# A change to a kernel

A Trainium2 kernel in Tile. Each change is traced through the code before it is run; then its result is given, and at the end why.

## The kernel

This version passes the check below.

~~~python
from contextlib import ExitStack
import numpy as np
import concourse.bass as bass
import concourse.tile as tile
from concourse import mybir
from concourse._compat import with_exitstack
F32 = mybir.dt.float32
AF = mybir.ActivationFunctionType
ALU = mybir.AluOpType
PSUM = bass.MemoryType.PSUM
DRAM = bass.MemoryType.DRAM
H, W, C = 48, 48, 96
L = H * W
DH = 96
NS = 16
NK = 4
R = 6
NBC = 2 * NS + R
P = 128
SEG = 48
BLKS = [(0, 10), (10, 10), (20, 10), (30, 10), (40, 8)]
BMAX = 480
WMAX = BMAX + 1
NG = 8
ORDER = [(0, sg) for sg in range(4)] + [(1, sg) for sg in range(3, -1, -1)]
LOAD_BC = (2, 3, 6, 7)
LOAD_DD = (3, 4)
NBUF = 6
UP = 96
UG = 73
UR = 7
NM = 3
FAR = 1e30
CH = 96
ON_POOL = {1: 1, 3: 2, 5: 1, 7: 2}
DIRS_SS = [(False, False), (True, False), (False, True), (True, True)]
DIRS_L2 = [(False, False), (False, True), (True, False), (True, True)]
def seq(t, col):
    if len(t.shape) == 2:
        return t.rearrange("p (h w) -> p w h" if col else "p (h w) -> p h w", w=W)
    return t.rearrange("p a (h w) -> p a w h" if col else "p a (h w) -> p a h w", w=W)
def rows(t, n):
    return t[:, :n].rearrange("p (r s) -> p r s", s=SEG)
class Block:
    def __init__(self, job, k, blk, first, last, rev):
        self.job, self.k, self.blk, self.first, self.last, self.rev = job, k, blk, first, last, rev
        self.r0, self.nr = BLKS[blk]
        self.n = self.nr * SEG
    def columns(self, restart):
        self.m = self.n + (0 if restart else 1)
        self.col = None if restart else self.n if self.rev else 0
        at = 0 if restart or self.rev else 1
        self.at = slice(at, at + self.n)
@with_exitstack
def vss_stack_kernel(ctx: ExitStack, tc: tile.TileContext, i: dict, out: bass.AP):
    nc = tc.nc
    nb = i["x"].shape[0]
    ctx.enter_context(tc.manual_schedule())
    const = ctx.enter_context(tc.tile_pool(name="const", bufs=1))
    dram = ctx.enter_context(tc.tile_pool(name="dram", bufs=1, space=DRAM))
    small = ctx.enter_context(tc.tile_pool(name="small", bufs=1))
    def images(name):
        return [dram.tile([C, L], F32, tag=f"{name}{b}", name=f"{name}{b}") for b in range(nb)]
    x1, x2, x3 = images("x1"), images("x2"), images("x3")
    def weights(pool, names):
        w = {}
        for name in names:
            shape = list(i[name].shape)
            w[name] = pool.tile(shape, F32, tag=f"w_{name}", name=f"w_{name}")
            nc.sync.dma_start(w[name], i[name])
        return w
    wc = weights(const, ("gmat", "ident", "red"))
    eps5 = const.tile([P, 1], F32, tag="eps5", name="eps5")
    nc.gpsimd.memset(eps5, 1e-5)
    ones = const.tile([DH, 1], F32, tag="ones", name="ones")
    nc.gpsimd.memset(ones, 1.0 / (2 * DH))
    mean = const.tile([DH, DH], F32, tag="mean", name="mean")
    nc.gpsimd.memset(mean, 1.0 / (2 * DH))
    def negexp(a):
        nc.scalar.activation(a, a, AF.Exp)
        nc.scalar.mul(a, a, -1.0)
    def broadcast(pool, name):
        n = i[name].shape[1]
        t = pool.tile([DH, n], F32, tag=f"w_{name}", name=f"w_{name}")
        nc.sync.dma_start(t, i[name].to_broadcast([DH, n]))
        return t
    def group_norm(x, into, psum, behind=lambda step: step()):
        got = {}
        yield from norm_scale(x, got, psum, behind)
        for r0, nr in BLKS:
            nc.scalar.activation(into(r0, nr), x[:, r0:r0 + nr, :], AF.Identity, bias=got["shift"], scale=got["rs"])
            yield
    def norm_scale(x, got, psum, behind=lambda step: step()):
        def mean_of(v):
            def run():
                got["p"] = psum()
                nc.tensor.matmul(got["p"][:C, :1], lhsT=wc["gmat"], rhs=v, start=True, stop=True)
            behind(run)
        st = small.tile([C, 6, nc.vector.BN_STATS_DIM], F32, tag="st", name="st")
        for n in range(6):
            nc.vector.bn_stats(st[:, n, :], x[:, 8 * n:8 * n + 8, :])
            if n % 2:
                yield
        mv = small.tile([C, 2], F32, tag="mv", name="mv")
        nc.vector.bn_aggr(mv, st)
        yield
        mean_of(mv[:, 0:1])
        yield
        gm = small.tile([C, 1], F32, tag="gm", name="gm")
        nc.vector.tensor_copy(gm, got["p"][:C, :1])
        dev = small.tile([C, 1], F32, tag="dev", name="dev")
        nc.vector.tensor_sub(dev, mv[:, 0:1], gm)
        nc.vector.tensor_mul(dev, dev, dev)
        nc.vector.tensor_add(dev, dev, mv[:, 1:2])
        for _ in range(7):
            yield
        mean_of(dev)
        yield
        rs = small.tile([C, 1], F32, tag="rs", name="rs", bufs=2)
        nc.scalar.activation(rs, got["p"][:C, :1], AF.Sqrt, bias=eps5[:C])
        yield
        nc.vector.reciprocal(rs, rs)
        shift = small.tile([C, 1], F32, tag="shift", name="shift", bufs=2)
        nc.vector.scalar_tensor_tensor(shift, gm, -1.0, rs, ALU.mult, ALU.mult)
        got["rs"], got["shift"] = rs, shift
        yield
    def scans(dirs, restart, a, pools, ps, stage1, opening, done, side, tail):
        blocks = [Block(job, k, blk, n == 0, n == len(BLKS) - 1, dirs[k][1])
                  for job in range(nb) for k in range(NK)
                  for n, blk in enumerate(range(len(BLKS))[::-1 if dirs[k][1] else 1])]
        for b in blocks:
            b.columns(restart)
        turns = [(b, q) for b in blocks for q in range(NG // 2)]
        nt = len(turns)
        carry = pools["carry"].tile([P, 24], F32, tag="carry", name="carry")
        zero = pools["carry"].tile([P, 6], F32, tag="zero", name="zero")
        nc.gpsimd.memset(zero, 0.0)
        dbus, das, bps, bcs, ys = {}, {}, {}, {}, {}
        later, ends = {}, []
        free = {n: 0 for n in range(NBUF)}
        def load_dd(b, half):
            t = pools["dd"].tile([P, 3 * 2 * WMAX], F32, tag="dd", name="dd")
            nc.sync.dma_start(t[:, :6 * b.m], b.dd[half].unsqueeze(1).to_broadcast([32, 4, 6 * b.m]))
            b.got[half] = t[:, :6 * b.m].rearrange("p (g t m) -> p g t m", g=3, t=2)
        def load_bc(t):
            b, slot = blocks[t // NG], t % NG
            sg = ORDER[slot][1]
            other = t - slot + NG - 1 - slot
            n = min(free, key=lambda n: free[n])
            free[n] = other
            r = pools["bc"].tile([P, 2 * BMAX], F32, tag=f"bc{n}", name=f"bc{n}")
            rows4 = b.bcd[8 * sg:8 * sg + 8, :].rearrange("(s w) n -> s (w n)", w=2)
            nc.sync.dma_start(r[:, :2 * b.n], rows4.unsqueeze(0).to_broadcast([32, 4, 2 * b.n]))
            bcs[t] = bcs[other] = r[:, :2 * b.n].rearrange("p (w n) -> p w n", w=2)
        def copy_b(t):
            if t >= NG * len(blocks):
                return
            b, slot = blocks[t // NG], t % NG
            if slot == NG // 2:
                bps[t] = bps[t - 1]
                return
            bps[t] = ps("b", 1)
            nc.scalar.copy(bps[t][:, :b.n], bcs[t][:, 0, :b.n])
        def units(tile, b, lo, hi):
            return tile[:, lo * b.m:hi * b.m].rearrange("p (u m) -> p u m", m=b.m)
        def make_dbu(t, engine):
            if t >= NG * len(blocks):
                return
            b, slot = blocks[t // NG], t % NG
            if t // 2 not in dbus:
                dbus[t // 2] = pools["dbu"].tile([P, 6 * WMAX], F32, tag="dbu", name="dbu")
            cut = 3 - ON_POOL.get(slot, 0)
            lo, hi = (0, cut) if engine is nc.vector else (cut, 3)
            if lo == hi:
                return
            o = units(dbus[t // 2], b, 3 * (slot % 2) + lo, 3 * (slot % 2) + hi)[:, :, b.at]
            du = b.got[ORDER[slot][0]][:, lo:hi, 1, b.at]
            by = bps[t][:, :b.n] if engine is nc.vector else bcs[t][:, 0, :b.n]
            engine.tensor_mul(o, du, by.unsqueeze(1).to_broadcast([P, hi - lo, b.n]))
        def bring(t):
            if t >= nt or restart:
                return
            b, q = turns[t]
            o = units(dbus[t], b, 0, 6)[:, :, b.col]
            nc.scalar.copy(o, zero if b.first else carry[:, 6 * q:6 * q + 6])
        def make_da(t, pair):
            if t >= nt:
                return
            b, q = turns[t]
            da = ps("da", 2, 1024)
            das[t, pair] = da
            for u in (2 * pair, 2 * pair + 1):
                half, sg = ORDER[2 * q + u // 3]
                ci = half * 12 + sg * 3 + u % 3
                at = (u - 2 * pair) * b.m
                nc.scalar.activation(da[:, at:at + b.m], b.got[half][:, u % 3, 0, :], AF.Exp, scale=a[:, b.k, ci:ci + 1])
        def scan(t, pair):
            b, q = turns[t]
            da = das.pop((t, pair))[:, :2 * b.m]
            db = dbus[t][:, 2 * pair * b.m:(2 * pair + 2) * b.m]
            if b.rev:
                da, db = da[:, ::-1], db[:, ::-1]
            nc.vector.tensor_tensor_scan(db, da, db, 0.0, ALU.mult, ALU.add)
        def keep(t, sub):
            b, q = turns[t]
            if b.last or restart:
                return
            last = b.at.start if b.rev else b.at.stop - 1
            nc.scalar.copy(carry[:, 6 * q + 3 * sub:6 * q + 3 * sub + 3], units(dbus[t], b, 3 * sub, 3 * sub + 3)[:, :, last])
        def make_hc(t, sub):
            b, q = turns[t]
            n = b.n
            h = units(dbus[t], b, 3 * sub, 3 * sub + 3)[:, :, b.at]
            nc.gpsimd.tensor_mul(h, h, bcs.pop(2 * t + sub)[:, 1, :n].unsqueeze(1).to_broadcast([P, 3, n]))
        def finish(at):
            while ends:
                b, half = ends.pop()
                for n, step in done(b, half, ys.pop((b, half))):
                    later.setdefault(at + n, []).append(step)
        def reduce(t, sub):
            b, q = turns[t]
            n = b.n
            half, slot = q // 2, 2 * (q % 2) + sub
            if slot == 0:
                ys[b, half] = ps("y", 1)
                lhsT, rhs = opening(b, half)
                nc.tensor.matmul(ys[b, half][:DH, :n], lhsT=lhsT, rhs=rhs, start=True, stop=False)
            y = ys[b, half]
            hc = units(dbus[t], b, 3 * sub, 3 * sub + 3)
            for g in range(3):
                nc.tensor.matmul(y[32 * g:32 * g + 32, :n], lhsT=wc["red"], rhs=hc[:, g, b.at], start=False, stop=(slot == 3))
            if slot == 3:
                ends.append((b, half))
            if sub == 1:
                dbus.pop(t)
        steps = {}
        def plan(b, at):
            b.got = {}
            sources(b, pools)
            for n, step in stage1(b).items():
                steps.setdefault(at + n, []).append(step)
        def run(t):
            for step in steps.pop(t, []):
                step()
        for n, b in enumerate(blocks[:2]):
            plan(b, NG * (n - 2))
        for t in range(-2 * NG, 0):
            run(t)
        for half in range(2):
            load_dd(blocks[0], half)
        for t in range(4):
            load_bc(t)
        for n in range(2):
            copy_b(n)
            make_dbu(n, nc.vector)
            make_dbu(n, nc.gpsimd)
        copy_b(2)
        bring(0)
        make_da(0, 0)
        beside = None
        def aside(at):
            for step in later.pop(at, []):
                step()
            nblk, slot = at // NG + 1, at % NG
            if nblk < len(blocks):
                if slot in LOAD_BC:
                    load_bc(NG * nblk + LOAD_BC.index(slot))
                if slot in LOAD_DD:
                    load_dd(blocks[nblk], LOAD_DD.index(slot))
            next(beside, None)
            run(at)
            while tail:
                tail.pop(0)()
        for t, (b, q) in enumerate(turns):
            at, nblk = 2 * t, t // (NG // 2)
            if q == 0:
                if nblk + 2 < len(blocks):
                    plan(blocks[nblk + 2], at)
                if b.k == 0 and b.first:
                    beside = side(b.job)
            scan(t, 0)
            if t > 0:
                keep(t - 1, 1)
                make_hc(t - 1, 1)
            make_dbu(at + 2, nc.vector)
            make_da(t, 1)
            make_dbu(at + 3, nc.gpsimd)
            if t > 0:
                reduce(t - 1, 0)
            scan(t, 1)
            make_da(t, 2)
            copy_b(at + 3)
            make_dbu(at + 3, nc.vector)
            aside(at)
            keep(t, 0)
            make_hc(t, 0)
            make_da(t + 1, 0)
            if t > 0:
                reduce(t - 1, 1)
            scan(t, 2)
            copy_b(at + 4)
            bring(t + 1)
            finish(at + 1)
            aside(at + 1)
            if q == NG // 2 - 1 and b.k == NK - 1 and b.last:
                for _ in beside:
                    while tail:
                        tail.pop(0)()
        keep(nt - 1, 1)
        make_hc(nt - 1, 1)
        for sub in range(2):
            reduce(nt - 1, sub)
        finish(2 * nt)
        while later:
            for step in later.pop(min(later)):
                step()
    def scan_pools(stack):
        def pool(name, bufs, **kw):
            return stack.enter_context(tc.tile_pool(name=name, bufs=bufs, **kw))
        ps = pool("ps", 1, space=PSUM)
        def psum(tag, bufs, n=512):
            return ps.tile([P, n], F32, tag=tag, name=f"ps_{tag}", bufs=bufs)
        pools = {"dd": pool("dd", 3), "bc": pool("bc", 1), "dbu": pool("dbu", 4),
                 "carry": pool("carry", 1), "dds": pool("dds", 1), "bcl": pool("bcl", 1),
                 "dr": pool("dr", 4, space=DRAM)}
        return pools, psum
    def sources(b, pools):
        b.dd = [pools["dr"].tile([32, 6 * b.m], F32, tag=f"dd{half}_{b.n}", name=f"dd{half}") for half in range(2)]
        b.bcd = pools["dr"].tile([2 * NS, b.n], F32, tag=f"bcd_{b.n}", name="bcd")
    def store_dd(b, half):
        nc.sync.dma_start(b.dd[half].rearrange("j (g m) -> g j m", g=3), b.dds[:, half, :2 * b.m])
    def sizes(b, half):
        t = b.dds[:, half]
        return [t[:, n * b.m:(n + 1) * b.m][:, b.at] for n in range(2)]
    def make_du(b, half, u):
        n = b.n
        dt, du = sizes(b, half)
        nc.gpsimd.tensor_mul(rows(du, n), rows(dt, n), u)
        if b.col is None:
            at = SEG - 1 if b.rev else 0
            nc.gpsimd.memset(rows(dt, n)[:, :, at:at + 1], FAR)
        else:
            nc.gpsimd.memset(b.dds[:, half, :2 * b.m].rearrange("p (t m) -> p t m", t=2)[:, :, b.col:b.col + 1], FAR)
    def ss2d(l, xin, xout, b0=0):
        stack = ExitStack()
        pools, ps = scan_pools(stack)
        def pool(name, bufs, **kw):
            return stack.enter_context(tc.tile_pool(name=name, bufs=bufs, **kw))
        wt, big, zp, lnp, xio = pool("wt", 1), pool("big", 3), pool("z", 1), pool("ln", 2), pool("xio", 2)
        zdr = pool("zdr", 3, space=DRAM)
        w = weights(wt, [f"{l}_{n}" for n in ("in", "cb", "xp", "dtb", "a", "d", "nw", "nb", "out")])
        dtw = wt.tile([NBC, NK, 2, DH], F32, tag="dtw", name="dtw")
        nc.sync.dma_start(dtw[2 * NS:], i[f"{l}_dtw"])
        a = w[f"{l}_a"]
        negexp(a)
        dsum = wt.tile([DH, 2], F32, tag="dsum", name="dsum")
        nc.vector.tensor_reduce(dsum, w[f"{l}_d"], mybir.AxisListType.X, ALU.add)
        dskip = wt.tile([DH, 2, DH], F32, tag="dskip", name="dskip")
        for half in range(2):
            nc.scalar.activation(dskip[:, half, :], wc["ident"], AF.Identity, scale=dsum[:, half:half + 1])
        taps = broadcast(wt, f"{l}_cw").rearrange("p (t e) -> p t e", t=9)
        nc.vector.tensor_mul(taps, taps, w[f"{l}_in"][:, :2 * DH].unsqueeze(1).to_broadcast([DH, 9, 2 * DH]))
        wnb = wt.tile([DH, 2, C], F32, tag="wnb", name="wnb")
        for half in range(2):
            nc.scalar.activation(wnb[:, half, :], w[f"{l}_out"][:, half, :], AF.Identity, scale=w[f"{l}_nb"][:, half:half + 1])
        xpad = wt.tile([C, H + 2, W + 2], F32, tag="xpad", name="xpad")
        nc.gpsimd.memset(xpad, 0.0)
        us, yss, zs = {}, {}, {}
        def side_psum():
            return ps("side", 1)
        def front(b):
            x = xpad[:, 1:1 + H, 1:1 + W]
            yield from group_norm(x, lambda r0, nr: xpad[:, 1 + r0:1 + r0 + nr, 1:1 + W], side_psum)
        def load_x(b):
            nc.sync.dma_start(xpad[:, 1:1 + H, 1:1 + W], seq(xin[b], False))
        def conv(b):
            us[b] = big.tile([DH, 2, L], F32, tag="big", name="u")
            zs[b] = zdr.tile([DH, 2, L], F32, tag="z", name="zd")
            for r0, nr in BLKS:
                n = nr * SEG
                for half in range(2):
                    pu = side_psum()
                    for slot in range(7):
                        for tap in ((0,), (1, 2), (3,), (4, 5), (6,), (7, 8), ())[slot]:
                            dy, dx = tap // 3, tap % 3
                            nc.tensor.matmul(pu[:DH, :n], lhsT=taps[:, tap, half * DH:(half + 1) * DH],
                                             rhs=xpad[:, r0 + dy:r0 + dy + nr, dx:dx + W],
                                             start=(tap == 0), stop=(tap == 8))
                        if slot == 6:
                            pz = ps("s1", 1)
                            nc.tensor.matmul(pz[:DH, :n], lhsT=w[f"{l}_in"][:, (2 + half) * DH:(3 + half) * DH],
                                             rhs=xpad[:, 1 + r0:1 + r0 + nr, 1:1 + W], start=True, stop=True)
                        yield
                    s = slice(r0 * W, r0 * W + n)
                    nc.scalar.activation(us[b][:, half, s], pu[:DH, :n], AF.Silu, bias=w[f"{l}_cb"][:, half:half + 1])
                    z = zp.tile([DH, BMAX], F32, tag="z", name="z")
                    nc.scalar.activation(z[:, :n], pz[:DH, :n], AF.Silu)
                    yield
                    nc.sync.dma_start(zs[b][:, half, s], z[:, :n])
        def post(b):
            y = yss[b]
            var = small.tile([CH, L // CH], F32, tag="var", name="var")
            for r0, nr in BLKS:
                n = nr * SEG
                s = slice(r0 * W, r0 * W + n)
                pm = side_psum()
                for half in range(2):
                    nc.tensor.matmul(pm[:DH, :n], lhsT=mean, rhs=y[:, half, s], start=(half == 0), stop=(half == 1))
                yield
                yc = y[:, :, s]
                nc.vector.tensor_sub(yc, yc, pm[:DH, :n].unsqueeze(1).to_broadcast([DH, 2, n]))
                yield
                sq = lnp.tile([DH, 2, BMAX], F32, tag="sq", name="sq", bufs=1)
                nc.scalar.activation(sq[:, :, :n], yc, AF.Square)
                yield
                pv = side_psum()
                for c in range(n // CH):
                    for half in range(2):
                        nc.tensor.matmul(pv[:CH, c:c + 1], lhsT=sq[:, half, c * CH:(c + 1) * CH], rhs=ones,
                                         start=(half == 0), stop=(half == 1))
                yield
                nc.vector.tensor_copy(var[:, r0 * W // CH:(r0 * W + n) // CH], pv[:CH, :n // CH])
                yield
            nc.scalar.activation(var, var, AF.Sqrt, bias=eps5[:CH])
            yield
            nc.vector.reciprocal(var, var)
            yield
            for r0, nr in BLKS:
                n = nr * SEG
                s = slice(r0 * W, r0 * W + n)
                z = lnp.tile([DH, 2, BMAX], F32, tag="zin", name="zin", bufs=1)
                nc.sync.dma_start(z[:, :, :n], zs[b][:, :, s])
                xi = xio.tile([C, BMAX], F32, tag="xi", name="xi")
                nc.sync.dma_start(xi[:, :n], xin[b][:, s])
                pr = side_psum()
                for c in range(n // CH):
                    at = r0 * W // CH + c
                    nc.tensor.matmul(pr[:DH, c * CH:(c + 1) * CH], lhsT=var[:, at:at + 1].to_broadcast([CH, DH]),
                                     rhs=wc["ident"], start=True, stop=True)
                yield
                for half in range(2):
                    nc.vector.scalar_tensor_tensor(y[:, half, s], y[:, half, s], w[f"{l}_nw"][:, half:half + 1], pr[:DH, :n],
                                                   ALU.mult, ALU.mult)
                yield
                nc.gpsimd.tensor_mul(y[:, :, s], y[:, :, s], z[:, :, :n])
                po = side_psum()
                for half in range(2):
                    nc.tensor.matmul(po[:C, :n], lhsT=wnb[:, half, :], rhs=z[:, half, :n], start=(half == 0), stop=False)
                yield
                for half in range(2):
                    nc.tensor.matmul(po[:C, :n], lhsT=w[f"{l}_out"][:, half, :], rhs=y[:, half, s],
                                     start=False, stop=(half == 1))
                yield
                nc.vector.tensor_add(xi[:, :n], xi[:, :n], po[:C, :n])
                yield
                nc.sync.dma_start(xout[b][:, s], xi[:, :n])
        def side(job):
            used = 0
            more = job + 1 < nb
            if more:
                load_x(job + 1)
            if job > 0:
                for _ in range(3):
                    used += 1
                    yield
                for _ in post(job - 1):
                    used += 1
                    yield
            if more:
                for _ in front(job + 1):
                    used += 1
                    yield
                while used < 10 * NG:
                    used += 1
                    yield
                yield from conv(job + 1)
        def stage1(b):
            n = b.n
            u = seq(us[b.job], dirs[b.k][0])[:, :, b.r0:b.r0 + b.nr, :]
            got = {}
            def raw(half):
                got["p"] = ps("s1", 1)
                nc.tensor.matmul(got["p"][:DH, :n], lhsT=dtw[2 * NS:, b.k, half, :], rhs=b.bcl[2 * NS:, :n],
                                 start=True, stop=True)
            def biased(half):
                nc.scalar.activation(sizes(b, half)[0], got["p"][:DH, :n], AF.Identity,
                                     bias=w[f"{l}_dtb"][:, b.k, half:half + 1])
            def s0():
                got["p"] = ps("s1", 1)
                for half in range(2):
                    nc.tensor.matmul(got["p"][:NBC, :n], lhsT=w[f"{l}_xp"][:, b.k, half, :], rhs=u[:, half],
                                     start=(half == 0), stop=(half == 1))
            def s1():
                b.bcl = pools["bcl"].tile([NBC, BMAX], F32, tag="bcl", name="bcl")
                nc.scalar.copy(b.bcl[:, :n], got["p"][:NBC, :n])
            def s3():
                nc.sync.dma_start(b.bcd, b.bcl[:2 * NS, :n])
                b.dds = pools["dds"].tile([DH, 2, 2 * WMAX], F32, tag="dds", name="dds")
                biased(0)
            def s5():
                biased(1)
                both = b.dds[:, :, b.at]
                nc.scalar.activation(both, both, AF.Softplus)
            def du(half):
                return lambda: make_du(b, half, u[:, half])
            def store(half):
                return lambda: store_dd(b, half)
            return {0: s0, 1: s1, 2: lambda: raw(0), 3: s3, 4: lambda: raw(1), 5: s5, 6: du(0), 7: du(1),
                    NG + 1: store(0), NG + 2: store(1)}
        def so_far(b, half):
            if b.job not in yss:
                yss[b.job] = big.tile([DH, 2, L], F32, tag="big", name="ysum")
            return seq(yss[b.job][:, half], dirs[b.k][0])[:, b.r0:b.r0 + b.nr, :]
        def opening(b, half):
            if b.k == 0:
                return dskip[:, half, :], us[b.job][:, half, b.r0 * W:b.r0 * W + b.n]
            return wc["ident"], so_far(b, half)
        def done(b, half, y):
            nc.scalar.copy(so_far(b, half), rows(y[:DH], b.n))
            return []
        dirs = DIRS_SS
        load_x(0)
        for _ in front(0):
            pass
        for _ in conv(0):
            pass
        scans(dirs, False, a, pools, ps, stage1, opening, done, side, [])
        for _ in post(nb - 1):
            pass
        stack.close()
    def lines(xin, xout):
        stack = ExitStack()
        pools, ps = scan_pools(stack)
        def pool(name, bufs, **kw):
            return stack.enter_context(tc.tile_pool(name=name, bufs=bufs, **kw))
        wt, xpool, up, gp = pool("wt", 1), pool("x", 2), pool("u", 3), pool("gated", 1)
        w = weights(wt, [f"l2_{n}" for n in ("inz", "cb", "xp", "dtb", "a", "d", "outb")])
        dtw = wt.tile([NBC, NK, 2, DH], F32, tag="dtw", name="dtw")
        nc.sync.dma_start(dtw[2 * NS:], i["l2_dtw"])
        a = w["l2_a"]
        negexp(a)
        taps = broadcast(wt, "l2_cw").rearrange("p (k t e) -> p k t e", k=NK, t=4)
        diag = wt.tile([DH, NK, 2, DH], F32, tag="diag", name="diag")
        wo = wt.tile([DH, NK, 2, C], F32, tag="wo", name="wo")
        wl = {}
        for name in ("l2_outpt", "l2_out", "l2_inu"):
            shape = i[name].shape
            t = pools["dbu"].tile([P, 6 * WMAX], F32, tag="dbu", name="dbu")
            t = t[:shape[0], :int(np.prod(shape[1:]))]
            nc.sync.dma_start(t, i[name].rearrange("p k h c -> p (k h c)" if len(shape) == 4 else "p k c -> p (k c)"))
            wl[name] = t.rearrange("p (k h c) -> p k h c" if len(shape) == 4 else "p (k c) -> p k c",
                                   **dict(zip("kh", shape[1:-1])))
        for k in range(NK):
            nc.vector.tensor_mul(taps[:, k], taps[:, k], wl["l2_inu"][:, k].unsqueeze(1).to_broadcast([DH, 4, 2 * DH]))
            for half in range(2):
                nc.scalar.activation(diag[:, k, half, :], wc["ident"], AF.Identity, scale=w["l2_d"][:, k, half:half + 1])
                p = ps("s1", 2)
                nc.tensor.matmul(p[:DH, :C], lhsT=wl["l2_outpt"][:, k, half, :], rhs=wl["l2_out"][:, k, :],
                                 start=True, stop=True)
                nc.scalar.copy(wo[:, k, half, :], p[:DH, :C])
        pad, step = 3, W + 3
        xpads = []
        for n in range(2):
            t = wt.tile([C, (H + 2 * pad) * step + 2 * pad], F32, tag=f"xpad{n}", name=f"xpad{n}")
            nc.gpsimd.memset(t, 0.0)
            xpads.append(t)
        xs = {}
        def shift(t, dy, dx):
            at = (pad + dy) * step + pad + dx
            return t[:, at:at + H * step].rearrange("p (h w) -> p h w", w=step)[:, :, :W]
        def load_x(b):
            xs[b] = xpool.tile([C, L], F32, tag="x", name="x")
            nc.sync.dma_start(xs[b], xin[b])
        def front(b, behind=lambda step: step()):
            xp = xpads[b % 2]
            yield from group_norm(seq(xs[b], False), lambda r0, nr: shift(xp, 0, 0)[:, r0:r0 + nr, :], lambda: ps("s1", 2),
                                  behind)
        def stage1(b):
            n = b.n
            col, rev = dirs[b.k]
            xp = xpads[b.job % 2]
            got = {}
            def shifted(off):
                v = shift(xp, off, 0).rearrange("p h w -> p w h") if col else shift(xp, 0, off)
                return v[:, b.r0:b.r0 + b.nr, :]
            def conv(half):
                def run():
                    got["u", half] = ps("s1", 2)
                    for tap in range(4):
                        off = tap - 3 if not rev else 3 - tap
                        nc.tensor.matmul(got["u", half][:DH, :n], lhsT=taps[:, b.k, tap, half * DH:(half + 1) * DH],
                                         rhs=shifted(off), start=(tap == 0), stop=(tap == 3))
                return run
            def s2():
                b.ub = up.tile([DH, 2, BMAX], F32, tag="ub", name="ub")
                for half in range(2):
                    nc.scalar.activation(b.ub[:, half, :n], got["u", half][:DH, :n], AF.Silu,
                                         bias=w["l2_cb"][:, b.k, half:half + 1])
            def s3():
                got["p"] = ps("s1", 2)
                for half in range(2):
                    nc.tensor.matmul(got["p"][:NBC, :n], lhsT=w["l2_xp"][:, b.k, half, :], rhs=b.ub[:, half, :n],
                                     start=(half == 0), stop=(half == 1))
            def s4():
                b.bcl = pools["bcl"].tile([NBC, BMAX], F32, tag="bcl", name="bcl")
                nc.scalar.copy(b.bcl[:, :n], got["p"][:NBC, :n])
            def s5():
                s4()
                for half in range(2):
                    got[half] = ps("s1", 2)
                    nc.tensor.matmul(got[half][:DH, :n], lhsT=dtw[2 * NS:, b.k, half, :], rhs=b.bcl[2 * NS:, :n],
                                     start=True, stop=True)
            def s6():
                nc.sync.dma_start(b.bcd, b.bcl[:2 * NS, :n])
                b.dds = pools["dds"].tile([DH, 2, 2 * WMAX], F32, tag="dds", name="dds")
                for half in range(2):
                    nc.scalar.activation(sizes(b, half)[0], got[half][:DH, :n], AF.Softplus,
                                         bias=w["l2_dtb"][:, b.k, half:half + 1])
            def s7():
                for half in range(2):
                    got["z", half] = ps("s1", 2)
                    nc.tensor.matmul(got["z", half][:DH, :n], lhsT=w["l2_inz"][:, b.k, half * DH:(half + 1) * DH],
                                     rhs=shifted(0), start=True, stop=True)
                make_du(b, 0, rows(b.ub[:, 0], n))
            def s8():
                b.zb = up.tile([DH, 2, BMAX], F32, tag="zb", name="zb")
                for half in range(2):
                    nc.scalar.activation(b.zb[:, half, :n], got["z", half][:DH, :n], AF.Silu)
                make_du(b, 1, rows(b.ub[:, 1], n))
            def store(half):
                return lambda: store_dd(b, half)
            return {1: conv(0), 2: conv(1), 3: s2, 4: s3, 5: s5, 6: s6, 7: s7, 8: s8,
                    NG + 1: store(0), NG + 2: store(1)}
        def opening(b, half):
            return diag[:, b.k, half, :], b.ub[:, half, :b.n]
        gated, tail = {}, []
        def done(b, half, y):
            n = b.n
            if half == 0:
                gated[b] = gp.tile([DH, 2, BMAX], F32, tag="gated", name="gated")
            nc.vector.tensor_mul(gated[b][:, half, :n], b.zb[:, half, :n], y[:DH, :n])
            if half == 0:
                return []
            got = {}
            def project():
                got["o"] = ps("s1", 2)
                t = gated.pop(b)
                for h in range(2):
                    nc.tensor.matmul(got["o"][:C, :n], lhsT=wo[:, b.k, h, :], rhs=t[:, h, :n], start=(h == 0), stop=(h == 1))
            def add():
                xv = seq(xs[b.job], dirs[b.k][0])[:, b.r0:b.r0 + b.nr, :]
                v = rows(got["o"][:C], n)
                if b.k == 0:
                    nc.vector.scalar_tensor_tensor(xv, v, w["l2_outb"], xv, ALU.add, ALU.add)
                else:
                    nc.vector.tensor_add(xv, xv, v)
                if b.k == NK - 1 and b.last:
                    nc.sync.dma_start(xout[b.job], xs[b.job])
            return [(2, project), (3, add)]
        def side(job):
            if job + 1 < nb:
                for _ in range(NG):
                    yield
                load_x(job + 1)
                for _ in range(3 * NG + 2):
                    yield
                yield from front(job + 1, tail.append)
        dirs = DIRS_L2
        load_x(0)
        for _ in front(0):
            pass
        scans(dirs, True, a, pools, ps, stage1, opening, done, side, tail)
        stack.close()
    def spectral(xin, xout):
        stack = ExitStack()
        def pool(name, bufs, **kw):
            return stack.enter_context(tc.tile_pool(name=name, bufs=bufs, **kw))
        wt, xpool, xtp, xhp, upp, zp, row, pp, dr = (
            pool("wt", 1), pool("x", 4), pool("xt", 1), pool("xh", 1), pool("up", 2), pool("z", 1), pool("row", 2),
            pool("ps", 1, space=PSUM), pool("dr", 2, space=DRAM))
        def ps(tag, bufs):
            return pp.tile([P, 512], F32, tag=tag, name=f"ps_{tag}", bufs=bufs)
        w = weights(wt, ("l1_w1", "l1_w1h", "l1_b1", "l1_w2", "l1_b2", "l1_coef", "upt", "downt"))
        coef, w2 = w["l1_coef"], w["l1_w2"]
        w2q = wt.tile([P, NM, C], F32, tag="w2q", name="w2q")
        w2l = wt.tile([P, NM, C], F32, tag="w2l", name="w2l")
        c01 = wt.tile([P, NM], F32, tag="c01", name="c01")
        nc.vector.tensor_mul(c01, coef[:, :, 1], w["l1_b1"])
        nc.vector.tensor_add(c01, c01, coef[:, :, 0])
        for m in range(NM):
            nc.vector.tensor_scalar(w2q[:, m, :], w2[:, m, :], coef[:, m, 2:3], None, ALU.mult)
            nc.vector.tensor_scalar(w2l[:, m, :], w2[:, m, :], coef[:, m, 1:2], None, ALU.mult)
        wlin = wt.tile([C, C], F32, tag="wlin", name="wlin")
        p = ps("a", 2)
        for m in range(NM):
            nc.tensor.matmul(p[:C, :C], lhsT=w["l1_w1h"][:, m, :], rhs=w2l[:, m, :], start=(m == 0), stop=(m == NM - 1))
        nc.scalar.copy(wlin, p[:C, :C])
        p = ps("a", 2)
        for m in range(NM):
            nc.tensor.matmul(p[:C, :1], lhsT=w2[:, m, :], rhs=c01[:, m:m + 1], start=(m == 0), stop=(m == NM - 1))
        bias = wt.tile([C, 1], F32, tag="bias", name="bias")
        nc.vector.tensor_add(bias, p[:C, :1], w["l1_b2"])
        bands = [(h0, min(UR, UG - h0)) for h0 in range(0, UG, UR)]
        xs, xts, norms, ups, ydd, wls = {}, {}, {}, {}, {}, {}
        def load(b):
            if b >= nb:
                return
            xs[b] = xpool.tile([C, L], F32, tag="x", name="x")
            nc.sync.dma_start(xs[b], xin[b])
            xts[b] = xtp.tile([H, C, W], F32, tag="xt", name="xt")
            nc.sync.dma_start(xts[b], xin[b].rearrange("c (h w) -> h c w", w=W))
        def heighten(b):
            if b >= nb:
                return
            xh = xhp.tile([UG, W, C], F32, tag="xh", name="xh")
            xt = xts.pop(b)
            for n, c0 in enumerate(range(0, C, 10)):
                ncs = min(10, C - c0)
                pu = ps("a", 2)
                nc.tensor.matmul(pu[:UG, :ncs * W], lhsT=w["upt"], rhs=xt[:, c0:c0 + ncs, :], start=True, stop=True)
                o = xh[:, :, c0:c0 + ncs].rearrange("p w c -> p c w")
                v = rows(pu[:UG], ncs * W)
                if n % 2:
                    nc.scalar.copy(o, v)
                else:
                    nc.vector.tensor_copy(o, v)
                yield
            d = dr.tile([UG, W, C], F32, tag="upd", name="upd")
            nc.sync.dma_start(d, xh)
            ups[b] = upp.tile([W, UG, C], F32, tag="up", name="up")
            nc.sync.dma_start(ups[b], d.rearrange("h w c -> w h c"))
        def norm(b):
            if b >= nb:
                return
            norms[b] = {}
            yield from norm_scale(seq(xs[b], False), norms[b], lambda: ps("a", 2))
            wl = row.tile([C, C], F32, tag="wl", name="wl")
            nc.scalar.activation(wl, wlin, AF.Identity, scale=norms[b]["rs"])
            p = ps("a", 2)
            nc.tensor.matmul(p[:C, :1], lhsT=wlin, rhs=norms[b]["shift"], start=True, stop=True)
            bl = row.tile([C, 1], F32, tag="bl", name="bl")
            nc.vector.tensor_add(bl, bias, p[:C, :1])
            wls[b] = wl, bl
            yield
        def lower(b):
            if b < 0:
                return
            z = zp.tile([UG, W, C], F32, tag="z", name="z")
            nc.sync.dma_start(z, ydd.pop(b).rearrange("w h c -> h w c"))
            yield
            x, (wl, bl) = xs.pop(b), wls.pop(b)
            for w0 in range(0, W, 10):
                nw = min(10, W - w0)
                xv = seq(x, True)[:, w0:w0 + nw, :]
                po = ps("a", 2)
                nc.tensor.matmul(po[:C, :nw * H], lhsT=wl, rhs=xv, start=True, stop=False)
                for j in range(nw):
                    nc.tensor.matmul(po[:C, j * H:(j + 1) * H], lhsT=z[:, w0 + j, :], rhs=w["downt"],
                                     start=False, stop=(j == nw - 1))
                nc.vector.scalar_tensor_tensor(xv, rows(po[:C], nw * H), bl, xv, ALU.add, ALU.add)
                yield
            nc.sync.dma_start(xout[b], x)
        xus, hqs, yms = {}, {}, {}
        def widen(b, n):
            h0, nh = bands[n]
            px = ps("a", 2)
            for j in range(nh):
                nc.tensor.matmul(px[:C, j * UG:(j + 1) * UG], lhsT=ups[b][:, h0 + j, :], rhs=w["upt"], start=True, stop=True)
            xus[n] = row.tile([C, UR * UG], F32, tag="xu", name="xu")
            nc.vector.tensor_scalar(xus[n][:, :nh * UG], px[:C, :nh * UG], norms[b]["rs"], norms[b]["shift"], ALU.mult, ALU.add)
        def hidden(n):
            m7 = bands[n][1] * UG
            hqs[n] = row.tile([P, NM, UR * UG], F32, tag="hq", name="hq")
            xu = xus.pop(n)
            for m in range(NM):
                ph = ps("h", 3)
                nc.tensor.matmul(ph[:, :m7], lhsT=w["l1_w1"][:, m * P:(m + 1) * P], rhs=xu[:, :m7], start=True, stop=True)
                nc.scalar.activation(hqs[n][:, m, :m7], ph[:, :m7], AF.Square, bias=w["l1_b1"][:, m:m + 1])
        def narrow(n):
            nh = bands[n][1]
            hq = hqs.pop(n)
            yms[n] = row.tile([UG, UR * C], F32, tag="ym", name="ym")
            for part, j0 in enumerate(range(0, nh, 4)):
                j1 = min(nh, j0 + 4)
                py = ps("y", 3)
                for j in range(j0, j1):
                    for m in range(NM):
                        nc.tensor.matmul(py[:UG, (j - j0) * C:(j - j0 + 1) * C], lhsT=hq[:, m, j * UG:(j + 1) * UG],
                                         rhs=w2q[:, m, :], start=(m == 0), stop=(m == NM - 1))
                if part:
                    nc.scalar.copy(yms[n][:, j0 * C:j1 * C], py[:UG, :(j1 - j0) * C])
                else:
                    nc.vector.tensor_copy(yms[n][:, j0 * C:j1 * C], py[:UG, :(j1 - j0) * C])
        def slim(b, n):
            h0, nh = bands[n]
            ym = yms.pop(n)
            yd = row.tile([W, UR * C], F32, tag="yd", name="yd")
            for part, j0 in enumerate(range(0, nh, 4)):
                j1 = min(nh, j0 + 4)
                pd = ps("y", 3)
                nc.tensor.matmul(pd[:W, :(j1 - j0) * C], lhsT=w["downt"], rhs=ym[:, j0 * C:j1 * C], start=True, stop=True)
                if part:
                    nc.scalar.copy(yd[:, j0 * C:j1 * C], pd[:W, :(j1 - j0) * C])
                else:
                    nc.vector.tensor_copy(yd[:, j0 * C:j1 * C], pd[:W, :(j1 - j0) * C])
            nc.sync.dma_start(ydd[b][:, h0:h0 + nh, :], yd[:, :nh * C].rearrange("p (h c) -> p h c", c=C))
        load(0)
        for g in (heighten(0), norm(0)):
            for _ in g:
                pass
        load(1)
        last = len(bands) - 1
        for b in range(nb):
            ydd[b] = dr.tile([W, UG, C], F32, tag="ydd", name="ydd")
            beside = [lower(b - 1), heighten(b + 1)]
            norming = norm(b + 1)
            for n in range(-1, last + 3):
                if n + 1 <= last:
                    widen(b, n + 1)
                if 0 <= n <= last:
                    hidden(n)
                if 1 <= n <= last + 1:
                    narrow(n - 1)
                if n >= 2:
                    slim(b, n - 2)
                if n >= 0:
                    g = beside[n >= 6]
                    for _ in range(2):
                        next(g, None)
                        next(norming, None)
            for g in (*beside, norming):
                for _ in g:
                    pass
            load(b + 2)
        for _ in lower(nb - 1):
            pass
        stack.close()
    ss2d("l0", i["x"], x1)
    spectral(x1, x2)
    lines(x2, x3)
    ss2d("l3", x3, out)
def _halves(a):
    a = a.reshape(*a.shape[:-1], 2, DH)
    return np.moveaxis(a, -1, 0)
def _per_chunk(a):
    a = a.reshape(NK, 2, 3, 32, 4, 4)
    return a.transpose(3, 5, 0, 1, 4, 2).reshape(P, NK, 24)
def _bc_first(a):
    bc = a[..., R:].reshape(*a.shape[:-1], 2, NS)
    return np.concatenate([np.moveaxis(bc, -2, -1).reshape(*a.shape[:-1], 2 * NS), a[..., :R]], axis=-1)
def _filters():
    n, m = np.arange(UG, dtype=np.float64), np.arange(H, dtype=np.float64)
    lo = UP // 4
    f = np.arange(-lo, lo + 1)
    wave = np.cos(2 * np.pi * (n[:, None] / UG - 2 * m[None, :] / UP)[..., None] * f)
    up = 2.0 / UP * wave.sum(-1)
    edge = np.where(np.abs(f) == lo, 0.5, 1.0)
    down = 1.0 / UG * (wave * edge).sum(-1)
    return np.float32(up.T), np.float32(down)
def _layouts(v):
    x = v["x"]
    d = {"x": x.transpose(0, 3, 1, 2).reshape(x.shape[0], C, L)}
    for l, p, names in (
        ("l0", "L0_conv_", ("x_proj_weight", "dt_projs_weight", "dt_projs_bias", "out_norm_w", "out_norm_b")),
        ("l3", "L3_conv_", ("x_proj_w", "dt_projs_w", "dt_projs_b", "ln_g", "ln_b")),
    ):
        xp, dtw, dtb, nw, nb = (v[p + n] for n in names)
        d[f"{l}_in"] = v[p + "in_proj_w"].T
        d[f"{l}_cw"] = v[p + "conv_w"].reshape(2 * DH, 9).T.reshape(1, -1)
        d[f"{l}_cb"] = _halves(v[p + "conv_b"])
        d[f"{l}_xp"] = _bc_first(xp.reshape(NK, NBC, 2, DH).transpose(3, 0, 2, 1))
        d[f"{l}_dtw"] = dtw.reshape(NK, 2, DH, R).transpose(3, 0, 1, 2)
        d[f"{l}_dtb"] = _halves(dtb)
        d[f"{l}_a"] = _per_chunk(v[p + "A_logs"])
        d[f"{l}_d"] = _halves(v[p + "Ds"].reshape(NK, 2 * DH)).transpose(0, 2, 1)
        d[f"{l}_nw"] = _halves(nw)
        d[f"{l}_nb"] = _halves(nb)
        d[f"{l}_out"] = v[p + "out_proj_w"].reshape(C, 2, DH).transpose(2, 1, 0)
    p = "L2_conv_"
    d["l2_inu"], d["l2_inz"] = np.split(v[p + "in_w"].transpose(1, 0, 2), 2, axis=-1)
    d["l2_cw"] = v[p + "conv_w"].transpose(0, 2, 1).reshape(1, -1)
    d["l2_cb"] = _halves(v[p + "conv_b"])
    d["l2_xp"] = _bc_first(v[p + "xproj_w"].reshape(NK, 2, DH, NBC).transpose(2, 0, 1, 3))
    d["l2_dtw"] = v[p + "dt_w"].reshape(NK, R, 2, DH).transpose(1, 0, 2, 3)
    d["l2_dtb"] = _halves(v[p + "dt_b"])
    d["l2_a"] = _per_chunk(v[p + "A_log"])
    d["l2_d"] = _halves(v[p + "Dp"])
    d["l2_outpt"] = v[p + "outp_w"].reshape(NK, 2, DH, C).transpose(3, 0, 1, 2)
    d["l2_out"] = v[p + "out_w"].reshape(NK, C, C).transpose(1, 0, 2)
    d["l2_outb"] = v[p + "out_b"].reshape(C, 1)
    p = "L1_conv_"
    d["l1_w1"] = v[p + "W1"].T
    d["l1_w1h"] = v[p + "W1"].reshape(NM, P, C).transpose(1, 0, 2)
    d["l1_b1"] = v[p + "b1"].reshape(NM, P).T
    d["l1_w2"] = v[p + "W2"].T.reshape(NM, P, C).transpose(1, 0, 2)
    d["l1_b2"] = v[p + "b2"].reshape(C, 1)
    d["l1_coef"] = v[p + "coef"].reshape(NM, P, 3).transpose(1, 0, 2)
    d["upt"], d["downt"] = _filters()
    d["ident"] = np.eye(C, dtype=np.float32)
    d["gmat"] = np.kron(np.eye(32), np.full((3, 3), 1 / 3)).astype(np.float32)
    d["red"] = np.repeat(np.eye(32, dtype=np.float32), 4, axis=0)
    return {k: np.ascontiguousarray(a) for k, a in d.items()}
def kernel(**inputs):
    import concourse.bacc as bacc
    from concourse.bass_utils import run_bass_kernel_spmd
    arrays = {f"in_{k}_dram": a for k, a in _layouts({k: np.asarray(a) for k, a in inputs.items()}).items()}
    nc = bacc.Bacc("TRN2", target_bir_lowering=False, num_devices=1)
    ins = {k[3:-5]: nc.dram_tensor(k, a.shape, mybir.dt.from_np(a.dtype), kind="ExternalInput").ap()
           for k, a in arrays.items()}
    nb = arrays["in_x_dram"].shape[0]
    out = nc.dram_tensor("out_0_dram", (nb, C, L), F32, kind="ExternalOutput").ap()
    with tile.TileContext(nc) as tc:
        vss_stack_kernel(tc, ins, out)
    r = run_bass_kernel_spmd(nc, [arrays], core_ids=[0])
    y = r.results[0]["out_0_dram"]
    return np.ascontiguousarray(y.reshape(nb, C, H, W).transpose(0, 2, 3, 1))
~~~

## The check

Each version is built for the chip and then run in the instruction-level simulator with its race detector on. The run must end, and the outputs must be finite and agree with the reference within bounds. A version can fail by a data race, a semaphore race, a deadlock, NaN or inf, wrong values, a read of memory that it has not written, or a refusal by the build. The simulator fills memory that was never written with NaN and refuses most reads of bytes that still belong to an earlier tile. Tile gives a tile its slot at its first write; tiles of one tag take their slots in the order in which the code first writes them, while other ready work may be reordered; a deadlock over slots is found when the kernel is built.

## Change 1, to the kernel above

~~~diff
--- before.py
+++ after.py
@@ -29,6 +29,7 @@
 UP = 96
 UG = 73
 UR = 7
+UCUT = (slice(0, 64), slice(64, UG))
 NM = 3
 FAR = 1e30
 CH = 96
@@ -726,7 +727,8 @@
                     nc.vector.tensor_copy(o, v)
                 yield
             d = dr.tile([UG, W, C], F32, tag="upd", name="upd")
-            nc.sync.dma_start(d, xh)
+            for s in UCUT:
+                nc.sync.dma_start(d[s], xh[s])
             ups[b] = upp.tile([W, UG, C], F32, tag="up", name="up")
             nc.sync.dma_start(ups[b], d.rearrange("h w c -> w h c"))
         def norm(b):
@@ -746,8 +748,11 @@
             if b < 0:
                 return
             z = zp.tile([UG, W, C], F32, tag="z", name="z")
-            nc.sync.dma_start(z, ydd.pop(b).rearrange("w h c -> h w c"))
-            yield
+            d = ydd.pop(b).rearrange("w h c -> h w c")
+            for s in UCUT:
+                nc.sync.dma_start(z[s], d[s])
+            for _ in range(12):
+                yield
             x, (wl, bl) = xs.pop(b), wls.pop(b)
             for w0 in range(0, W, 10):
                 nw = min(10, W - w0)
@@ -812,8 +817,7 @@
         last = len(bands) - 1
         for b in range(nb):
             ydd[b] = dr.tile([W, UG, C], F32, tag="ydd", name="ydd")
-            beside = [lower(b - 1), heighten(b + 1)]
-            norming = norm(b + 1)
+            beside = [lower(b - 1), heighten(b + 1), norm(b + 1)]
             for n in range(-1, last + 3):
                 if n + 1 <= last:
                     widen(b, n + 1)
@@ -823,12 +827,9 @@
                     narrow(n - 1)
                 if n >= 2:
                     slim(b, n - 2)
-                if n >= 0:
-                    g = beside[n >= 6]
-                    for _ in range(2):
-                        next(g, None)
-                        next(norming, None)
-            for g in (*beside, norming):
+                for g in beside + beside:
+                    next(g, None)
+            for g in beside:
                 for _ in g:
                     pass
             load(b + 2)
~~~

### Trace

1. Hunks in order.
 - `UCUT = (slice(0, 64), slice(64, UG))`: a new constant, rows 0..63 and 64..72.
 - `heighten`: the store of `xh` into DRAM tile `upd` becomes two DMAs.
 - `lower`: the load of `z` (tag `z`, 1 buffer) from `ydd` becomes two DMAs, and twelve yields replace one.
 - `norm(b + 1)` joins `beside`. The separate `norming` is gone.
 - The driver advances all three generators twice per `n`, starting at n = -1. Previously one of lower/heighten and `norming` advanced twice each, from n = 0. Touched: PSUM tag `a` (2 buffers), tags `wl` and `bl` in pool `row` (2), `rs`/`shift` (2), and `xh`, `up`, `xt`.

2. Do the cuts cover everything? UG = 73, so the rows are 64 + 9 = 73, with no gap or overlap. In `heighten`, `d[s]` and `xh[s]` are both [64,48,96], then [9,48,96]. In `lower`, the rearranged `d` is [73,48,96] with h first, and `z[s]` takes h on its partitions. The SBUF side steps partitions in dim 0 only. The DRAM side of the second load is a view with 96-element contiguous runs, so descriptors stay at 64*48 and 9*48 runs in total, far below the 65,535-per-engine limit in the Trainium skill's DMA page. The later read `d.rearrange("h w c -> w h c")` depends on both stores through the tile, and Tile emits both waits. These two hunks are sound.

3. Call counts. `bands` has 11 entries, so last = 10 and n runs -1..12, giving 14 trips and 28 calls per generator. Call numbers per trip: n=-1 has 1,2; n=1 has 5,6; n=5 has 13,14; n=6 has 15,16; n=7 has 17,18.
 - `lower`: call 1 issues the DMAs and calls 2..12 only yield. Calls 13..17 are w0 = 0,10,20,30,40, and call 18 stores.
 - `heighten`: calls 1..10 each take a PSUM `a` tile, and call 11 does the DMAs.
 - `norm`: calls 1..3 are bn_stats, 4 is bn_aggr, 5 is the first `mean_of`, 6 reads it. Calls 7..12 are idle yields, 13 is the second `mean_of`, 14 reads it, 15 is reciprocal and shift, and 16 writes `wl`, runs the matmul and writes `bl`.

4. Is PSUM tag `a` short while `got["p"]` is held across a yield? After norm call 5 comes lower 6 (no tile), then heighten 6 (one tile), then norm 6 reads p. Both calls sit in trip n = 1, so no `widen` falls between them. One other tile with two slots fits, because heighten 5's tile was copied out before. After norm 13 comes lower 14 (one tile, in the slot that lower 13 has evacuated), while heighten is exhausted. Norm 14 then reads, again inside one trip. Norm 16 writes and reads its p within one call. Tag `a` holds.

5. Are `rs` and `shift` safe? During outer trip b, `widen(b, ...)` reads `norms[b]`. Norm call 14 creates rs for b+1, reusing the slot of b-1. The readers of b-1 were the widens and norm calls 15 and 16 of that image, all already issued, so two buffers suffice.

6. Are `up`, `xt`, `xh` safe? `ups[b+1]` takes the slot of b-1, whose widens are over. `xts[b+1]` was loaded by `load(1)` or by the earlier `load(b + 2)`. `z` is loaded at n = -1 from `ydd[b-1]`, whose slims were all issued in the previous outer trip. The previous z has had its last matmul. These close.

7. Are `wl` and `bl`, with two buffers, enough? The live sets change because `lower` is now delayed. Take b = 1 with images 0, 1, 2.
 - `wl`/`bl` of image 0 are popped by `lower(0)` at call 13 and read through call 17: `lhsT=wl` on TensorE and `bl` in `scalar_tensor_tensor` on VectorE.
 - `wl`/`bl` of image 1 wait for `lower(1)` in the next outer trip.
 - `norm(2)` at call 16 writes image 2's: `nc.scalar.activation(wl, wlin, ...)` and `nc.vector.tensor_add(bl, bias, p[:C, :1])`.
 Issue order is lower 16 (w0 = 30), norm 16 (n = 6), then `widen(1, 8)` and the rest of n = 7, then lower 17 (w0 = 40). At norm 16 both slots hold tiles that still have readers ahead.

8. Was this so before? The old `lower` used calls 2..6 for its five pieces, in trips n = 0..2, while norm's sixteenth call fell at n = 7. Image 0's pair was therefore free by then. The twelve yields push lower's last piece one call past norm 16.

9. What happens at the slot? The third `bl` is first written by a VectorE `tensor_add`, which needs image 0's `bl` released. That release depends on every accessor, and the last is the VectorE `scalar_tensor_tensor` of lower 17, later on the same engine. The kernel enters `tc.manual_schedule()`, so the written order is taken as each engine's order, and VectorE is a strict FIFO. The add waits for an instruction behind itself. `wl` adds a second knot: the ScalarE activation waits for lower 17's matmul. ScalarE then does no work behind it, such as `hidden(7)`'s Square, and `narrow(7)` and `slim` follow from that. This is a cycle on every run, found when slots are allocated.

10. Does image count matter? The cycle needs b-1 >= 0 and b+1 < nb, so nb >= 3. The shape of `x` is not printed. The pools hint at it: `x` has 4 buffers, `zdr` 3, and `load(b + 2)` exists, none of which two images would need. With nb = 2, b = 0 has no `lower` and b = 1 has no `norm`, and nothing would collide.

11. Weighing. The DMA cuts, PSUM tag `a`, and the `rs`/`shift`/`up`/`z` lifetimes all hold. The fault is the third `wl`/`bl` pair requested at norm call 16 while lower call 17 still has to read the first pair. Tile's slot tracking turns that into a wait rather than an overwrite, so stale values or a race are not expected. The forecast is a deadlock over slots at build. The remaining doubt is whether nb is at least three and whether the builder could move lower 17 ahead.

Verdict before the run: it deadlocks (chance of passing: 10 in 100).

### Result

The version deadlocked.

~~~text
DeadlockException: Deadlock detected!
Tile wl_30326 (needed by I-30327, InstActivation from kernel.py::740) is waiting for a slot of tag 'wl' (without tag= or offset=, a tile's tag is its name) of pool 'row' (bufs=2); all of that tag's slots are held by wl_29210, wl_29627.
Tile bl_30330 (needed by I-30331, InstTensorTensor from kernel.py::744) is waiting for a slot of tag 'bl' (without tag= or offset=, a tile's tag is its name) of pool 'row' (bufs=2); all of that tag's slots are held by bl_29214, bl_29631.
Tile ps_y_30382 (needed by I-30383, InstMatmult from kernel.py::806) is waiting for a slot of tag 'y' of pool 'ps' (bufs=3); all of that tag's slots are held by ps_y_30353, ps_y_30367, ps_y_30379.
If the tiles on a line above must be live at the same time, raise bufs= for their tag or give some of them another tag.
  line 913, in kernel: with tile.TileContext(nc) as tc:
~~~

## Trying a fix

Steps 7 to 9 found it: wl_30326 and bl_30330 are the third pair, and both slots of each tag are held, by wl_29210 and wl_29627 and by bl_29214 and bl_29631. The ps_y_30382 line likely follows from blocked ScalarE. Three live pairs need three buffers.

~~~diff
--- before.py
+++ after.py
@@ -737,9 +737,9 @@
             norms[b] = {}
             yield from norm_scale(seq(xs[b], False), norms[b], lambda: ps("a", 2))
-            wl = row.tile([C, C], F32, tag="wl", name="wl")
+            wl = row.tile([C, C], F32, tag="wl", name="wl", bufs=3)
             nc.scalar.activation(wl, wlin, AF.Identity, scale=norms[b]["rs"])
             p = ps("a", 2)
             nc.tensor.matmul(p[:C, :1], lhsT=wlin, rhs=norms[b]["shift"], start=True, stop=True)
-            bl = row.tile([C, 1], F32, tag="bl", name="bl")
+            bl = row.tile([C, 1], F32, tag="bl", name="bl", bufs=3)
             nc.vector.tensor_add(bl, bias, p[:C, :1])
             wls[b] = wl, bl
~~~

Norm call 16 now takes a free third slot, so neither write waits for lower call 17. Lower 17 frees the first pair long before the next image's norm call 16. The twelve yields and the new interleaving stay. The extra cost is one 384-byte and one small slot per partition, on spectral tiles totalling roughly 186 thousand bytes, which should fit. A second fault hidden by the early stop is the remaining doubt. Chance of passing: 92 in 100.

The patched version passed the check.

The run confirms the cause: with a third slot for `wl` and `bl` the build ends and the check passes; the patched version was not run on a chip. The patch cures the fault for the check and adds no order. It keeps the twelve yields and the interleaving, and gives up only a little on-chip memory. The `ps_y_30382` line does not follow from blocked ScalarE alone: the three held tiles are the two of `narrow(6)` and the first of `slim(5)`, and VectorE, which stands at the `bl` add, copies two of them out, ScalarE the other. Shortening the delay in `lower` to eleven yields would put its last piece ahead of norm call 16, but no run tested that.

## Why change 1 failed

The deciding rule is that a slot is freed only after its tile's last access, so a first write in need of that slot must not stand, in its engine's fixed order, ahead of that access or of anything that the access waits for. The check states that a tile takes its slot at its first write; the message shows the other half. Before the change, `lower` finished its pieces at n = 2 and `norm` wrote the pair at n = 7.

On a chip. The build stops while the instructions are being ordered, so no program exists and nothing reaches a chip.

The trace in hindsight. Steps 7 and 8 and the `bl` part of step 9 decided it and hold: the count of norm call 16 against lower call 17, both slots taken, and the wait of an instruction on a later one of its own queue. Step 9's second knot, over `wl`, is a wait but no cycle of its own: `narrow(7)` comes after lower 17, and with VectorE free TensorE would reach lower 17's matmul and release `wl`. Here TensorE is held before it, at the second matmul of `slim(5)`, for want of a `y` slot. The patch raises both tags, so the run does not tell the two apart; the written order does. Steps 10 and 11 left the number of images open, since the shape of `x` is not printed; step 10's inference from buffer counts was a guess. The message settles it: a third pair was requested with two held, so at least three images exist, and the builder did not move call 17 ahead. The cuts and the other tags named sound stand unchanged in the patched version, which passed.

To carry over. When a change delays one generator or starts another earlier, recount by call number which per-image tiles are live at each first write, and compare that with `bufs` of their tag, including tiles handed over through a dictionary such as `wls`. Where more are live than there are slots, see whether the wait can end.
